# A change to a kernel

A Trainium2 kernel in Tile for eight cores. Each change is traced through the code before it is run; then its result is given, and at the end why.

## The inputs

From the reference program:

~~~python
kernel_name = 'mk_flamingo_gated_d1_seqx_r2_db0393'
~~~

The reference program's inputs, by name, type and shape, before any split over the cores:

~~~text
x: bfloat16 [16, 256, 512]
ctx_1024: bfloat16 [16, 256, 512]
g_xattn: bfloat16 [1]
g_ffn: bfloat16 [1]
L0_xattn_igate_w: bfloat16 [8, 1536]
L0_xattn_igate_b: bfloat16 [8]
L0_xattn_fgate_w: bfloat16 [8, 1536]
L0_xattn_fgate_b: bfloat16 [8]
L0_xattn_ln_scale: bfloat16 [512]
L0_ffn_router_w: bfloat16 [16, 512]
L0_ffn_expert_gate: bfloat16 [16, 512, 256]
L0_ffn_expert_up: bfloat16 [16, 512, 256]
L0_ffn_expert_down: bfloat16 [16, 256, 512]
L0_ffn_shared_gate: bfloat16 [512, 512]
L0_ffn_shared_up: bfloat16 [512, 512]
L0_ffn_shared_down: bfloat16 [512, 512]
~~~

## The kernel

This version passes the check below.

~~~python
from concourse import mybir
import concourse.bass as bass
from concourse.libnrt import PhysicalAddress, get_dma_mask_from_physical, logical_to_physical_core_id
F32 = mybir.dt.float32
F32R = mybir.dt.float32r
BF = mybir.dt.bfloat16
U32 = mybir.dt.uint32
ALU = mybir.AluOpType
ACTF = mybir.ActivationFunctionType
P = 128
D = 512
NH = 8
DH = 64
E = 16
CAP = 64
SL = E * CAP
def input_shard_spec():
    c = ("core_a", "core_b", "hbm")
    return {"x": (c, None, None), "ctx_1024": (c, None, None)}
def kernel(tc, ins, outs):
    nc = tc.nc
    V, S, G, T, SP = nc.vector, nc.scalar, nc.gpsimd, nc.tensor, nc.sync
    out = outs[0]
    ins = {k: v[tuple(slice(None) for _ in v.shape)] for k, v in ins.items()}
    from contextlib import ExitStack
    with ExitStack() as st:
        cp = st.enter_context(tc.sbuf_pool(name="const", bufs=1))
        wp = st.enter_context(tc.sbuf_pool(name="wts", bufs=1))
        pp = st.enter_context(tc.sbuf_pool(name="pers", bufs=1))
        k2 = st.enter_context(tc.sbuf_pool(name="work2", bufs=2))
        wr = st.enter_context(tc.sbuf_pool(name="wrot", bufs=5))
        t3 = st.enter_context(tc.sbuf_pool(name="t3", bufs=8))
        dmp = st.enter_context(tc.sbuf_pool(name="dmp", bufs=11))
        k3 = st.enter_context(tc.sbuf_pool(name="work3", bufs=4))
        k1 = st.enter_context(tc.sbuf_pool(name="work1", bufs=1))
        k4 = st.enter_context(tc.sbuf_pool(name="work4", bufs=4))
        psA = st.enter_context(tc.psum_pool(name="psA", bufs=6))
        psO = st.enter_context(tc.psum_pool(name="psO", bufs=1))
        blk = tc.block(schedule_with_timeline_sim=True)
        blk.__enter__()
        S.preload_act_table_set("natural_log_exp_and_others")
        def bank(dt=F32):
            n = 512 if dt != BF else 1024
            return psA.tile([P, n], dt, name="bk", tag="bk")
        xs = [pp.tile([P, 2, D], BF, name=f"x{b}") for b in range(2)]
        cs_ = [pp.tile([P, 2, D], BF, name=f"c{b}") for b in range(2)]
        graw = k4.tile([16, 3 * D], BF, name="graw", tag="graw", bufs=1)
        rraw = k4.tile([16, D], BF, name="rraw", tag="rraw", bufs=1)
        gbias = cp.tile([P, 16], BF, name="gbias")
        gg = cp.tile([P, 2], BF, name="gg")
        lnsc = k4.tile([P, D], BF, name="lnsc", tag="lnsc", bufs=1)
        def ldx(q, b, i):
            q.dma_start(out=xs[b][:, i, :], in_=ins["x"][b, i * P:(i + 1) * P, :])
        ldx(SP, 0, 0)
        S.dma_start(out=cs_[0][:], in_=ins["ctx_1024"][0].rearrange("(n p) d -> p n d", p=P))
        ldx(SP, 0, 1)
        S.dma_start(out=graw[0:8, :], in_=ins["L0_xattn_igate_w"])
        SP.dma_start(out=graw[8:16, :], in_=ins["L0_xattn_fgate_w"])
        SP.dma_start(out=xs[1][:], in_=ins["x"][1].rearrange("(n p) d -> p n d", p=P))
        SP.dma_start(out=cs_[1][:], in_=ins["ctx_1024"][1].rearrange("(n p) d -> p n d", p=P))
        SP.dma_start(out=gbias[:, 0:8], in_=ins["L0_xattn_igate_b"].unsqueeze(0).broadcast_to([P, 8]))
        SP.dma_start(out=gbias[:, 8:16], in_=ins["L0_xattn_fgate_b"].unsqueeze(0).broadcast_to([P, 8]))
        SP.dma_start(out=rraw[:], in_=ins["L0_ffn_router_w"])
        SP.dma_start(out=lnsc[:], in_=ins["L0_xattn_ln_scale"].unsqueeze(0).broadcast_to([P, D]))
        SP.dma_start(out=gg[:, 0:1], in_=ins["g_xattn"].unsqueeze(0).broadcast_to([P, 1]))
        SP.dma_start(out=gg[:, 1:2], in_=ins["g_ffn"].unsqueeze(0).broadcast_to([P, 1]))
        wsg = wp.tile([P, 4, D], BF, name="wsg")
        wsu = wp.tile([P, 4, D], BF, name="wsu")
        wsd = wp.tile([P, 4, D], BF, name="wsd")
        SP.dma_start(out=wsg[:], in_=ins["L0_ffn_shared_gate"].rearrange("(k p) i -> p k i", p=P))
        SP.dma_start(out=wsu[:], in_=ins["L0_ffn_shared_up"].rearrange("(k p) i -> p k i", p=P))
        def load_pair(pr):
            e = pr * 2
            tg = wr.tile([P, 2, 4, 256], BF, name="weg", tag="weg")
            tu = wr.tile([P, 2, 4, 256], BF, name="weu", tag="weu")
            td = wr.tile([P, 2, 2, D], BF, name="wed", tag="wed")
            SP.dma_start(out=tg[:], in_=ins["L0_ffn_expert_gate"][e:e + 2].rearrange("e (k p) i -> p e k i", p=P))
            SP.dma_start(out=tu[:], in_=ins["L0_ffn_expert_up"][e:e + 2].rearrange("e (k p) i -> p e k i", p=P))
            SP.dma_start(out=td[:], in_=ins["L0_ffn_expert_down"][e:e + 2].rearrange("e (k p) i -> p e k i", p=P))
            return tg, tu, td
        wpair = {pr: load_pair(pr) for pr in range(5)}
        SP.dma_start(out=wsd[:], in_=ins["L0_ffn_shared_down"].rearrange("(k p) i -> p k i", p=P))
        onesf = cp.tile([P, P], F32, name="onesf")
        V.memset(onesf[:], 1.0)
        idf = cp.tile([P, P], F32, name="idf")
        G.affine_select(out=idf[:], in_=onesf[:], pattern=[[1, P]], compare_op=ALU.is_equal, fill=0.0, base=0, channel_multiplier=-1)
        idb = cp.tile([P, P], BF, name="idb")
        V.tensor_copy(out=idb[:], in_=idf[:])
        mhalf = cp.tile([P, 2], F32, name="mhalf")
        V.memset(mhalf[:], -0.5)
        epsc = cp.tile([P, 2], F32, name="epsc")
        V.memset(epsc[:, 0:1], 1e-5)
        V.memset(epsc[:, 1:2], -2.0794415416798357)
        pm1 = cp.tile([P, NH, 2], F32, name="pm1")
        V.memset(pm1[:], -1.0)
        V.memset(pm1[:, :, 0:1], 1.0)
        onesb = cp.tile([P, P], BF, name="onesb")
        V.memset(onesb[:], 1.0)
        mneg = cp.tile([P, P], BF, name="mneg")
        V.memset(mneg[:], 0.0)
        zer = cp.tile([96, 256], F32, name="zer")
        V.memset(zer[:], 0.0)
        trif = cp.tile([P, P], F32, name="trif")
        G.affine_select(out=trif[:], in_=onesf[:], pattern=[[1, P]], compare_op=ALU.is_ge, fill=0.0, base=0, channel_multiplier=-1)
        sel8 = cp.tile([96, NH], F32, name="sel8")
        V.tensor_tensor(out=sel8[:], in0=idf[0:96, 0:8], in1=idf[0:96, 32:40], op=ALU.add)
        V.tensor_tensor(out=sel8[:], in0=sel8[:], in1=idf[0:96, 64:72], op=ALU.add)
        sel = cp.tile([96, NH, P], BF, name="sel")
        S.mul(out=sel[:], in_=sel8[:].unsqueeze(2).broadcast_to([96, NH, P]), mul=-1.0)
        aps = [pp.tile([P, 2, 3, 32], F32, name=f"ap{b}") for b in range(2)]
        for b in range(2):
            V.memset(aps[b][:], 0.0)
        G.affine_select(out=mneg[:], in_=mneg[:], pattern=[[1, P]], compare_op=ALU.is_ge, fill=-1e30, base=0, channel_multiplier=-1)
        trib = cp.tile([P, P], BF, name="trib")
        io16 = cp.tile([P, E], F32, name="io16")
        iot = cp.tile([P, CAP, E], BF, name="iot")
        wT = cp.tile([P, 12, 16], BF, name="wT")
        pw = bank(BF)
        for c in range(12):
            T.transpose(pw[:, c * 16:c * 16 + 16], graw[:, c * P:(c + 1) * P], idb[0:16, 0:16])
        V.tensor_scalar(out=wT[:, 0:4].rearrange("p a b -> p (a b)"), in0=pw[:, 0:64], scalar1=8.0, scalar2=None, op0=ALU.mult)
        V.tensor_copy(out=wT[:, 4:12].rearrange("p a b -> p (a b)"), in_=pw[:, 64:192])
        wrT = cp.tile([P, 4, 16], BF, name="wrT")
        tg2 = cp.tile([P, 2], F32, name="tg2")
        scx = cp.tile([P, D], F32, name="scx")
        def late_consts():
            G.affine_select(out=trib[:], in_=onesb[:], pattern=[[1, P]], compare_op=ALU.is_ge, fill=0.0, base=-1, channel_multiplier=-1)
            G.iota(iot[:], pattern=[[1, CAP], [0, E]], base=1, channel_multiplier=0, allow_small_or_imprecise_dtypes=True)
            G.iota(io16[:], pattern=[[1, E]], base=0, channel_multiplier=0, allow_small_or_imprecise_dtypes=True)
            pw = bank(BF)
            for c in range(4):
                T.transpose(pw[:, c * 16:c * 16 + 16], rraw[:, c * P:(c + 1) * P], idb[0:16, 0:16])
            V.tensor_copy(out=wrT[:].rearrange("p a b -> p (a b)"), in_=pw[:, 0:64])
            S.activation(out=tg2[:], in_=gg[:], func=ACTF.Exp, scale=2.0)
            V.tensor_scalar_add(out=tg2[:], in0=tg2[:], scalar1=1.0)
            V.reciprocal(out=tg2[:], in_=tg2[:])
            V.tensor_scalar(out=tg2[:], in0=tg2[:], scalar1=-2.0, scalar2=1.0, op0=ALU.mult, op1=ALU.add)
            V.tensor_scalar(out=scx[:], in0=lnsc[:], scalar1=tg2[:, 0:1], scalar2=None, op0=ALU.mult)
        def rstd2(mv, act, sixteen=False):
            rs = k4.tile([P, 2], F32, name="rs", tag="rs")
            if act:
                S.activation(out=rs[:], in_=mv[:, :, 1], func=ACTF.Ln, bias=epsc[:, 0:1])
                S.activation(out=rs[:], in_=rs[:], func=ACTF.Exp, scale=-0.5, bias=epsc[:, 1:2] if sixteen else 0.0)
            else:
                V.tensor_scalar(out=rs[:], in0=mv[:, :, 1], scalar1=1e-5, scalar2=None, op0=ALU.add)
                G.tensor_tensor(out=rs[:], in0=rs[:], in1=mhalf[:], op=ALU.pow)
            return rs
        def stats(srcs):
            mv = k4.tile([P, 2, 2], F32, name="mv", tag="mv")
            for i, s in enumerate(srcs):
                stt = k4.tile([P, 6], F32, name="bst", tag="bst")
                V.bn_stats(out=stt[:], in_=s)
                V.bn_aggr(out=mv[:, i, :], in_=stt[:])
            return mv
        st_ = [dict() for _ in range(2)]
        def stage1(b):
            d = st_[b]
            qh = t3.tile([P, 4, 256], BF, name="qh", tag="t3")
            ql = t3.tile([P, 4, 256], BF, name="ql", tag="t3")
            kT = t3.tile([P, 4, 256], BF, name="kT", tag="t3")
            va = pp.tile([P, 2, NH, 66], F32R, name=f"va{b}")
            gt = pp.tile([P, 2, 16], F32, name=f"gt{b}")
            d.update(qh=qh, ql=ql, kT=kT, va=va, gt=gt)
            mv = stats([xs[b][:, i, :] for i in range(2)])
            rs = rstd2(mv, True, True)
            for i in range(2):
                tsl = slice(i * P, (i + 1) * P)
                pk = bank(BF)
                for c in range(4):
                    T.transpose(pk[:, c * P:(c + 1) * P], cs_[b][:, i, c * P:(c + 1) * P], idb[:])
                S.copy(out=kT[:, :, tsl], in_=pk[:, 0:512].rearrange("p (c t) -> p c t", c=4))
            yield
            for i in range(2):
                tsl = slice(i * P, (i + 1) * P)
                q32 = k4.tile([P, D], F32, name="q32", tag="w512")
                V.tensor_scalar(out=q32[:], in0=xs[b][:, i, :], scalar1=mv[:, i, 0:1], scalar2=rs[:, i:i + 1], op0=ALU.subtract, op1=ALU.mult)
                pt = bank()
                for c in range(4):
                    T.transpose(pt[:, c * P:(c + 1) * P], q32[:, c * P:(c + 1) * P], idf[:])
                S.copy(out=qh[:, :, tsl], in_=pt[:].rearrange("p (c t) -> p c t", c=4))
                V.tensor_tensor(out=ql[:, :, tsl], in0=pt[:].rearrange("p (c t) -> p c t", c=4), in1=qh[:, :, tsl], op=ALU.subtract)
                yield
            pg = bank()
            for i in range(2):
                tsl = slice(i * P, (i + 1) * P)
                n = 0
                for (l, w0) in ((kT, 4), (kT, 8), (qh, 0), (ql, 0)):
                    for c in range(4):
                        T.matmul(pg[:, i * 16:i * 16 + 16], lhsT=l[:, c, tsl], rhs=wT[:, w0 + c, :], start=(n == 0), stop=(n == 15))
                        n += 1
            V.tensor_tensor(out=gt[:], in0=pg[:, 0:32].rearrange("p (i g) -> p i g", i=2), in1=gbias[:].unsqueeze(1).broadcast_to([P, 2, 16]), op=ALU.add)
            for i in range(2):
                G.tensor_copy(out=va[:, i, :, 0:64], in_=cs_[b][:, i, :].rearrange("p (h d) -> p h d", h=NH))
                G.tensor_copy(out=va[:, i, :, 64:66], in_=pm1[:])
            yield
        def stage2(b):
            d = st_[b]
            gt = d["gt"]
            f = gt[:, :, 8:16]
            ab = k2.tile([P, 2, 8], F32, name="ab", tag="ab")
            S.activation(out=ab[:], in_=f, func=ACTF.Abs)
            S.activation(out=ab[:], in_=ab[:], func=ACTF.Exp, scale=-1.0)
            S.activation(out=ab[:], in_=ab[:], func=ACTF.Ln, bias=1.0)
            lf = k2.tile([P, 2, 8], F32, name="lf", tag="lf")
            V.scalar_tensor_tensor(out=lf[:], in0=f, scalar=0.0, in1=ab[:], op0=ALU.min, op1=ALU.subtract)
            yield
            pc = bank()
            T.matmul(pc[:, 0:8], lhsT=trif[:], rhs=lf[:, 0, :], start=True, stop=True)
            T.matmul(pc[:, 8:16], lhsT=onesf[:], rhs=lf[:, 0, :], start=True, stop=False)
            T.matmul(pc[:, 8:16], lhsT=trif[:], rhs=lf[:, 1, :], start=False, stop=True)
            csb = k2.tile([P, 2, 8], F32, name="csb", tag="csb")
            ap = aps[b]
            for i in range(2):
                V.tensor_tensor(out=ap[:, i, :, 0:8], in0=gt[:, i, 0:8].unsqueeze(1).broadcast_to([P, 3, 8]),
                                in1=pc[:, i * 8:i * 8 + 8].unsqueeze(1).broadcast_to([P, 3, 8]), op=ALU.subtract)
            pa = bank()
            for i in range(2):
                T.transpose(pa[0:96, i * P:(i + 1) * P], ap[:, i].rearrange("p g h -> p (g h)"), idf[:])
            V.tensor_copy(out=csb[:], in_=pc[:, 0:16].rearrange("p (i h) -> p i h", i=2))
            yield
            M = k1.tile([96, 256], F32, name="M", tag="M")
            V.tensor_tensor_scan(out=M[:], data0=zer[:], data1=pa[0:96, 0:256], initial=-3e38, op0=ALU.add, op1=ALU.max)
            Ms = pp.tile([96, 256], BF, name=f"Ms{b}")
            r1 = k1.tile([96, 256], F32, name="r1", tag="r1")
            hb = k1.tile([96, 256], BF, name="hb", tag="hb")
            hb2 = k1.tile([96, 256], BF, name="hb2", tag="hb2")
            V.tensor_copy(out=hb[:], in_=M[:])
            S.copy(out=Ms[0:32], in_=M[0:32])
            V.tensor_tensor(out=r1[:], in0=M[:], in1=hb[:], op=ALU.subtract)
            S.copy(out=Ms[32:64], in_=r1[32:64])
            V.tensor_copy(out=hb2[64:96], in_=r1[64:96])
            V.tensor_tensor(out=Ms[64:96], in0=r1[64:96], in1=hb2[64:96], op=ALU.subtract)
            d.update(Ms=Ms, ap=ap, Dm=[None] * NH)
            yield
            pm = bank()
            for i in range(2):
                T.transpose(pm[:, i * 8:i * 8 + 8], M[0:8, i * P:(i + 1) * P], idf[0:8, 0:8])
            emx = pp.tile([P, 2, 8], F32, name=f"emx{b}")
            V.tensor_tensor(out=csb[:], in0=csb[:], in1=pm[:, 0:16].rearrange("p (i h) -> p i h", i=2), op=ALU.add)
            S.activation(out=emx[:], in_=csb[:], func=ACTF.Exp, scale=-1.0)
            V.tensor_scalar_add(out=emx[:], in0=emx[:], scalar1=1e-6)
            d.update(emx=emx)
            yield
        def dmat(b, h):
            d = st_[b]
            Ms, ap = d["Ms"], d["ap"]
            Dh = dmp.tile([P, 384], F32, name="Dm", tag="Dm")
            pb = bank()
            T.matmul(pb[:, 0:256], lhsT=sel[:, h, :], rhs=Ms[:, 0:256], start=True, stop=False)
            T.matmul(pb[:, 256:384], lhsT=sel[:, h, :], rhs=Ms[:, 128:256], start=False, stop=False)
            T.matmul(pb[:, 0:128], lhsT=idb[:], rhs=mneg[:], start=False, stop=False)
            T.matmul(pb[:, 256:384], lhsT=idb[:], rhs=mneg[:], start=False, stop=True)
            S.activation(out=Dh[:, 0:256], in_=pb[:, 0:256], func=ACTF.Exp, bias=ap[:, 0, 0, h:h + 1])
            S.activation(out=Dh[:, 256:384], in_=pb[:, 256:384], func=ACTF.Exp, bias=ap[:, 1, 0, h:h + 1])
            d["Dm"][h] = Dh
        def dmats(b):
            for h in range(NH):
                dmat(b, h)
                yield
        def stage3(b, early=False):
            d = st_[b]
            qh, ql, kT, va, emx = (d[k] for k in ("qh", "ql", "kT", "va", "emx"))
            hn = [k4.tile([P, NH, DH], F32, name="hn", tag="w512") for i in range(2)]
            bst = [k4.tile([P, 2, 6], F32, name="bsth", tag="bsth") for i in range(2)]
            for g in range(2):
                o = psO.tile([P, 2, 512], F32, name="po", tag="po")
                for pr in range(2):
                    hs = [g * 4 + pr * 2, g * 4 + pr * 2 + 1]
                    c = hs[0] // 2
                    sc = [bank(), bank()]
                    for (q, fl) in ((qh, 0), (ql, 1)):
                        for s, p0 in ((sc[0], 0), (sc[1], 64)):
                            ps = slice(p0, p0 + 64)
                            T.matmul(s[:, 0:256], lhsT=kT[ps, c, 0:128], rhs=q[ps, c, :], start=(fl == 0), stop=(fl == 1))
                    for (q, fl) in ((qh, 0), (ql, 1)):
                        for s, p0 in ((sc[0], 0), (sc[1], 64)):
                            ps = slice(p0, p0 + 64)
                            T.matmul(s[:, 256:384], lhsT=kT[ps, c, 128:256], rhs=q[ps, c, 128:256], start=(fl == 0), stop=(fl == 1))
                    if not early:
                        dmat(b, hs[0])
                        dmat(b, hs[1])
                    for j, h in enumerate(hs):
                        C = k3.tile([P, 384], F32R, name="C", tag="C")
                        V.tensor_tensor(out=C[:], in0=sc[j][:, 0:384], in1=d["Dm"][h][:], op=ALU.mult)
                        os = slice((h % 4) * 66, (h % 4) * 66 + 66)
                        T.matmul(o[:, 0, os], lhsT=C[:, 0:128], rhs=va[:, 0, h, :], start=True, stop=True)
                        T.matmul(o[:, 1, os], lhsT=C[:, 128:256], rhs=va[:, 0, h, :], start=True, stop=False)
                        T.matmul(o[:, 1, os], lhsT=C[:, 256:384], rhs=va[:, 1, h, :], start=False, stop=True)
                        yield
                ov = o[:, :, 0:264].rearrange("p i (h d) -> p i h d", h=4)
                den = k4.tile([P, 2, 4], F32, name="den", tag="den")
                V.scalar_tensor_tensor(out=den[:], in0=ov[:, :, :, 64], scalar=1e-6, in1=emx[:, :, g * 4:g * 4 + 4], op0=ALU.add, op1=ALU.max)
                V.scalar_tensor_tensor(out=den[:], in0=ov[:, :, :, 65], scalar=1e-6, in1=den[:], op0=ALU.add, op1=ALU.max)
                V.reciprocal(out=den[:], in_=den[:])
                for i in range(2):
                    V.tensor_tensor(out=hn[i][:, g * 4:g * 4 + 4, :], in0=ov[:, i, :, 0:64], in1=den[:, i].unsqueeze(2).broadcast_to([P, 4, 64]), op=ALU.mult)
                for i in range(2):
                    V.bn_stats(out=bst[i][:, g, :], in_=hn[i][:, g * 4:g * 4 + 4, :].rearrange("p h d -> p (h d)"))
                yield
            d["x1"] = [pp.tile([P, D], F32, name=f"x1{b}{i}") for i in range(2)]
            hf = [hn[i][:].rearrange("p h d -> p (h d)") for i in range(2)]
            mv = k4.tile([P, 2, 2], F32, name="mv", tag="mv")
            for i in range(2):
                V.bn_aggr(out=mv[:, i, :], in_=bst[i][:])
            rs = rstd2(mv, b == 0)
            for i in range(2):
                V.scalar_tensor_tensor(out=hf[i], in0=hf[i], scalar=mv[:, i, 0:1], in1=scx[:], op0=ALU.subtract, op1=ALU.mult)
            yield
            for i in range(2):
                V.scalar_tensor_tensor(out=d["x1"][i][:], in0=hf[i], scalar=rs[:, i:i + 1], in1=xs[b][:, i, :], op0=ALU.mult, op1=ALU.add)
            yield
        def stage4(b):
            d = st_[b]
            xh = t3.tile([P, 4, 256], BF, name="xh", tag="t3")
            xl = t3.tile([P, 4, 256], BF, name="xl", tag="t3")
            xnb = [pp.tile([P, D], BF, name=f"xnb{b}{i}") for i in range(2)]
            Pm = [k2.tile([P, CAP, E], BF, name="Pm", tag="Pm") for i in range(2)]
            Pw = [k2.tile([P, E, CAP], BF, name="Pw", tag="Pw") for i in range(2)]
            d.update(xh=xh, xnb=xnb, Pm=Pm, Pw=Pw)
            mv = stats([d["x1"][i][:] for i in range(2)])
            rs = rstd2(mv, b == 0)
            yield
            for i in range(2):
                tsl = slice(i * P, (i + 1) * P)
                xn = k4.tile([P, D], F32, name="xn", tag="w512")
                V.tensor_scalar(out=xn[:], in0=d["x1"][i][:], scalar1=mv[:, i, 0:1], scalar2=rs[:, i:i + 1], op0=ALU.subtract, op1=ALU.mult)
                G.tensor_copy(out=xnb[i][:], in_=xn[:])
                pt = bank()
                for c in range(4):
                    T.transpose(pt[:, c * P:(c + 1) * P], xn[:, c * P:(c + 1) * P], idf[:])
                S.copy(out=xh[:, :, tsl], in_=pt[:].rearrange("p (c t) -> p c t", c=4))
                V.tensor_tensor(out=xl[:, :, tsl], in0=pt[:].rearrange("p (c t) -> p c t", c=4), in1=xh[:, :, tsl], op=ALU.subtract)
                yield
            pl = bank()
            for i in range(2):
                tsl = slice(i * P, (i + 1) * P)
                n = 0
                for l in (xh, xl):
                    for c in range(4):
                        T.matmul(pl[:, i * 16:i * 16 + 16], lhsT=l[:, c, tsl], rhs=wrT[:, c, :], start=(n == 0), stop=(n == 7))
                        n += 1
            lg = k2.tile([P, 2, E], F32, name="lg", tag="lg")
            V.tensor_copy(out=lg[:], in_=pl[:, 0:32].rearrange("p (i e) -> p i e", i=2))
            mx = k2.tile([P, 2, 8], F32, name="mx", tag="mx")
            ix = k2.tile([P, 2, 8], U32, name="ix", tag="ix")
            for i in range(2):
                V.max_with_indices(out_max=mx[:, i], out_indices=ix[:, i], in_=lg[:, i])
            ixf = k2.tile([P, 2, 2], F32, name="ixf", tag="ixf")
            V.tensor_copy(out=ixf[:], in_=ix[:, :, 0:2])
            oh = k2.tile([P, 2, 2, E], BF, name="oh", tag="oh")
            V.tensor_tensor(out=oh[:].rearrange("p i k e -> p (i k) e"), in0=io16[:].unsqueeze(1).broadcast_to([P, 4, E]),
                            in1=ixf[:].rearrange("p i k -> p (i k)").unsqueeze(2).broadcast_to([P, 4, E]), op=ALU.is_equal)
            Mk = k2.tile([P, 2, E], BF, name="Mk", tag="Mk")
            V.tensor_tensor(out=Mk[:], in0=oh[:, :, 0], in1=oh[:, :, 1], op=ALU.add)
            pr = bank()
            T.matmul(pr[:, 0:16], lhsT=trib[:], rhs=Mk[:, 0, :], start=True, stop=True)
            T.matmul(pr[:, 16:32], lhsT=onesb[:], rhs=Mk[:, 0, :], start=True, stop=False)
            T.matmul(pr[:, 16:32], lhsT=trib[:], rhs=Mk[:, 1, :], start=False, stop=True)
            df = k2.tile([P, 2], F32, name="df", tag="df")
            V.tensor_tensor(out=df[:], in0=mx[:, :, 0], in1=mx[:, :, 1], op=ALU.subtract)
            S.activation(out=df[:], in_=df[:], func=ACTF.Tanh, scale=0.5)
            pos = k2.tile([P, 2, E], BF, name="pos", tag="pos")
            V.scalar_tensor_tensor(out=pos[:], in0=pr[:, 0:32].rearrange("p (i e) -> p i e", i=2), scalar=1.0, in1=Mk[:], op0=ALU.add, op1=ALU.mult)
            for i in range(2):
                V.tensor_tensor(out=Pm[i][:], in0=iot[:],
                                in1=pos[:, i].unsqueeze(1).broadcast_to([P, CAP, E]), op=ALU.is_equal)
            yield
            w1 = k2.tile([P, 2, 2], F32, name="w1", tag="w1")
            V.tensor_scalar(out=w1[:, :, 0], in0=df[:], scalar1=0.5, scalar2=0.5, op0=ALU.mult, op1=ALU.add)
            V.tensor_scalar(out=w1[:, :, 1], in0=df[:], scalar1=-0.5, scalar2=0.5, op0=ALU.mult, op1=ALU.add)
            wo = k2.tile([P, 2, 2, E], F32, name="wo", tag="wo")
            V.tensor_tensor(out=wo[:].rearrange("p i k e -> p (i k) e"), in0=oh[:].rearrange("p i k e -> p (i k) e"),
                            in1=w1[:].rearrange("p i k -> p (i k)").unsqueeze(2).broadcast_to([P, 4, E]), op=ALU.mult)
            wg = k2.tile([P, 2, E], BF, name="wg", tag="wg")
            V.tensor_tensor(out=wg[:], in0=wo[:, :, 0], in1=wo[:, :, 1], op=ALU.add)
            for i in range(2):
                G.tensor_tensor(out=Pw[i][:].rearrange("p e s -> p s e"), in0=Pm[i][:], in1=wg[:, i].unsqueeze(1).broadcast_to([P, CAP, E]), op=ALU.mult)
            yield
        def shared_up(b):
            d = st_[b]
            xh = d["xh"]
            ash = t3.tile([P, 4, 256], BF, name="ash", tag="t3")
            d["ash"] = ash
            for c0 in range(0, 4):
                gu = bank()
                for j, w in enumerate((wsg, wsu)):
                    for k in range(4):
                        T.matmul(gu[:, j * 256:(j + 1) * 256], lhsT=w[:, k, c0 * P:(c0 + 1) * P], rhs=xh[:, k, :], start=(k == 0), stop=(k == 3))
                sg = k4.tile([P, 256], BF, name="sg", tag="sg")
                S.activation(out=sg[:], in_=gu[:, 0:256], func=ACTF.Silu)
                V.tensor_tensor(out=ash[:, c0, :], in0=sg[:], in1=gu[:, 256:512], op=ALU.mult)
                yield
        def stage5(b, mine, order, evac):
            d = st_[b]
            xnb, Pm, Pw, ash = (d[k] for k in ("xnb", "Pm", "Pw", "ash"))
            xg = pp.tile([P, 4, SL], BF, name="xg", tag="xg")
            n = 0
            for s in range(2):
                for c in range(4):
                    pd = bank()
                    for i in range(2):
                        T.matmul(pd[:].rearrange("p (e s) -> p e s", e=8), lhsT=xnb[i][:, c * P:(c + 1) * P], rhs=Pm[i][:].rearrange("p s e -> p e s")[:, s * 8:(s + 1) * 8, :], start=(i == 0), stop=(i == 1))
                    evac(n)(out=xg[:, c, s * 512:(s + 1) * 512], in_=pd[:])
                    n += 1
                    yield
            Gt = pp.tile([P, 2, 8, P], BF, name="Gt", tag="Gt")
            y = pp.tile([P, 8, D], BF, name="y", tag="y")
            def gate_up(pr):
                tgw, tuw, tdw = wpair[pr]
                gu = bank()
                for j, w in enumerate((tgw, tuw)):
                    for e2 in range(2):
                        e = pr * 2 + e2
                        for c in range(2):
                            o0 = j * 256 + e2 * 128 + c * 64
                            for k in range(4):
                                T.matmul(gu[:, o0:o0 + 64], lhsT=w[:, e2, k, c * P:(c + 1) * P], rhs=xg[:, k, e * CAP:(e + 1) * CAP], start=(k == 0), stop=(k == 3))
                sg = k4.tile([P, 256], BF, name="sg", tag="sg")
                S.activation(out=sg[:], in_=gu[:, 0:256], func=ACTF.Silu)
                aT = k4.tile([P, 2, 2, 64], BF, name="aT", tag="aT")
                V.tensor_tensor(out=aT[:].rearrange("p a b c -> p (a b c)"), in0=sg[:], in1=gu[:, 256:512], op=ALU.mult)
                return aT
            def down(pr, aT, n):
                tdw = wpair[pr][2]
                py = bank()
                for c in range(2):
                    for e2 in range(2):
                        T.matmul(py[e2 * 64:(e2 + 1) * 64, :], lhsT=aT[:, e2, c, :], rhs=tdw[:, e2, c, :], start=(c == 0), stop=(c == 1))
                evac(n)(out=y[:, pr, :], in_=py[:])
            groups = [order[i:i + 2] for i in range(0, 8, 2)]
            prev = None
            for gi, gr in enumerate(groups):
                cur = []
                for pr in gr:
                    cur.append((pr, gate_up(pr)))
                    yield
                if gi == 1:
                    for i in range(2):
                        pg = bank(BF)
                        for c in range(8):
                            T.transpose(pg[:, c * P:(c + 1) * P], Pw[i][:].rearrange("p e s -> p (e s)")[:, c * P:(c + 1) * P], idb[:])
                        (S.copy if i else V.tensor_copy)(out=Gt[:, i].rearrange("p c t -> p (c t)"), in_=pg[:])
                        yield
                for n, (pr, aT) in enumerate(prev or []):
                    down(pr, aT, n)
                    yield
                prev = cur
            for n, (pr, aT) in enumerate(prev):
                down(pr, aT, n)
                yield
            for i in range(2):
                o = bank()
                for c in range(4):
                    T.matmul(o[:], lhsT=ash[:, c, i * P:(i + 1) * P], rhs=wsd[:, c, :], start=(c == 0), stop=False)
                for n, c in enumerate(order):
                    T.matmul(o[:], lhsT=Gt[:, i, c, :], rhs=y[:, c, :], start=False, stop=(n == 7))
                V.scalar_tensor_tensor(out=mine[:, i, :], in0=o[:], scalar=tg2[:, 1:2], in1=d["x1"][i][:], op0=ALU.mult, op1=ALU.add)
                yield
        def chain(*gs):
            for g in gs:
                yield from g
        def run(*gs):
            for g in gs:
                for _ in g:
                    pass
        def weave(a, na, b, nb):
            a, b = iter(a), iter(b)
            la = lb = True
            while la or lb:
                for _ in range(na):
                    if la:
                        la = next(a, a) is not a
                for _ in range(nb):
                    if lb:
                        lb = next(b, b) is not b
        mines = [pp.tile([P, 2, D], BF, name=f"mine{b}") for b in range(2)]
        alt = lambda n: (V.tensor_copy if n % 2 else S.copy)
        onA = lambda n: S.copy
        def lz(f, *a):
            yield from f(*a)
        def late():
            late_consts()
            yield
        run(stage1(0))
        weave(stage2(0), 1, lz(stage1, 1), 1)
        weave(stage3(0), 2, chain(late(), lz(stage2, 1)), 1)
        weave(stage4(0), 1, lz(dmats, 1), 2)
        def loads(prs):
            t = {}
            for pr in prs:
                e = pr * 2
                tg = wr.tile([P, 2, 4, 256], BF, name="weg", tag="weg")
                tu = wr.tile([P, 2, 4, 256], BF, name="weu", tag="weu")
                SP.dma_start(out=tg[:], in_=ins["L0_ffn_expert_gate"][e:e + 2].rearrange("e (k p) i -> p e k i", p=P))
                SP.dma_start(out=tu[:], in_=ins["L0_ffn_expert_up"][e:e + 2].rearrange("e (k p) i -> p e k i", p=P))
                t[pr] = (tg, tu)
            for pr in prs:
                e = pr * 2
                td = wr.tile([P, 2, 2, D], BF, name="wed", tag="wed")
                SP.dma_start(out=td[:], in_=ins["L0_ffn_expert_down"][e:e + 2].rearrange("e (k p) i -> p e k i", p=P))
                wpair[pr] = t[pr] + (td,)
        def weave2(a, b, counts):
            b = iter(b)
            for j, _ in enumerate(a):
                for _ in range(counts[j] if j < len(counts) else counts[-1]):
                    next(b, None)
            for _ in b:
                pass
        loads((5, 6, 7))
        weave2(chain(lz(stage3, 1, True), lz(stage4, 1)), chain(lz(shared_up, 0), lz(stage5, 0, mines[0], list(range(8)), onA)), [1] * 10 + [2, 3, 4, 3, 3, 4])
        loads((0, 1, 2))
        run(shared_up(1), stage5(1, mines[1], [3, 4, 5, 6, 7, 0, 1, 2], alt))
        blk.__exit__(None, None, None)
        ev = nc.dram_tensor("evbuf", [2, 8, P, 2 * D], BF, kind="Internal")
        phys = lambda l, nd: PhysicalAddress.from_phys(logical_to_physical_core_id(l, nd, trn_type="TRN2"))
        with tc.collective(replica_groups=[list(range(8))], shared_outs=[ev[b] for b in range(2)], sems=2) as cc:
            for b in range(2):
                mf = mines[b][:].rearrange("p n d -> p (n d)")
                for arm in tc.SwitchCoreId([mybir.EngineType.Pool, mybir.EngineType.SP], n=512):
                    rank = arm.logical % 8
                    base = arm.logical - rank
                    nd = arm.node_id_4
                    dst = logical_to_physical_core_id(base % 128, nd, trn_type="TRN2")
                    if rank:
                        pa = PhysicalAddress.from_phys(dst)
                        mask = get_dma_mask_from_physical(arm.pa.phys, dst)
                        cc.remote_dma(ev[b, rank], mf, remote_sem=cc.sems[b], pid=pa.pnc, routing_id=arm.pa.rid, dma_engine_mask=mask)
                    else:
                        cc.wait_entry_barrier(synchronizes=[ev[b]])
                        tot = 0
                        for r in range(1, 8):
                            src = logical_to_physical_core_id(base % 128 + r, nd, trn_type="TRN2")
                            tot += bin(get_dma_mask_from_physical(src, dst)).count("1")
                        cc.wait_inc(cc.sems[b], tot, acquire=[ev[b]])
                        SP.dma_start(out=out[b].rearrange("(n p) d -> p n d", p=P), in_=mines[b][:])
                        for r in range(1, 8):
                            SP.dma_start(out=out[2 * r + b].rearrange("(n p) d -> p n d", p=P), in_=ev[b, r].rearrange("p (n d) -> p n d", n=2))
~~~

## The check

Each version is built for the chip and then run in the instruction-level simulator with its race detector on. The run must end, and the outputs must be finite and agree with the reference within bounds. A version can fail by a data race, a semaphore race, a deadlock, NaN or inf, wrong values, a read of memory that it has not written, or a refusal by the build. The simulator fills memory that was never written with NaN and refuses most reads of bytes that still belong to an earlier tile. Tile gives a tile its slot at its first write; tiles of one tag take their slots in the order in which the code first writes them, while other ready work may be reordered; a deadlock over slots is found when the kernel is built.

## Change 1, to the kernel above

~~~diff
--- before.py
+++ after.py
@@ -29,7 +29,7 @@
         pp = st.enter_context(tc.sbuf_pool(name="pers", bufs=1))
         k2 = st.enter_context(tc.sbuf_pool(name="work2", bufs=2))
         wr = st.enter_context(tc.sbuf_pool(name="wrot", bufs=5))
-        t3 = st.enter_context(tc.sbuf_pool(name="t3", bufs=8))
+        t3 = st.enter_context(tc.sbuf_pool(name="t3", bufs=7))
         dmp = st.enter_context(tc.sbuf_pool(name="dmp", bufs=11))
         k3 = st.enter_context(tc.sbuf_pool(name="work3", bufs=4))
         k1 = st.enter_context(tc.sbuf_pool(name="work1", bufs=1))
@@ -153,6 +153,8 @@
                 V.bn_aggr(out=mv[:, i, :], in_=stt[:])
             return mv
         st_ = [dict() for _ in range(2)]
+        cmax = pp.tile([P, 2], F32, name="cmax")
+        cint = pp.tile([1, 1], mybir.dt.int32, name="cint")
         def stage1(b):
             d = st_[b]
             qh = t3.tile([P, 4, 256], BF, name="qh", tag="t3")
@@ -311,7 +313,7 @@
             yield
         def stage4(b):
             d = st_[b]
-            xh = t3.tile([P, 4, 256], BF, name="xh", tag="t3")
+            xh = pp.tile([P, 4, 256], BF, name="xh", tag="xh")
             xl = t3.tile([P, 4, 256], BF, name="xl", tag="t3")
             xnb = [pp.tile([P, D], BF, name=f"xnb{b}{i}") for i in range(2)]
             Pm = [k2.tile([P, CAP, E], BF, name="Pm", tag="Pm") for i in range(2)]
@@ -356,26 +358,81 @@
             T.matmul(pr[:, 0:16], lhsT=trib[:], rhs=Mk[:, 0, :], start=True, stop=True)
             T.matmul(pr[:, 16:32], lhsT=onesb[:], rhs=Mk[:, 0, :], start=True, stop=False)
             T.matmul(pr[:, 16:32], lhsT=trib[:], rhs=Mk[:, 1, :], start=False, stop=True)
+            T.matmul(pr[:, 32:48], lhsT=onesb[:], rhs=Mk[:, 0, :], start=True, stop=False)
+            T.matmul(pr[:, 32:48], lhsT=onesb[:], rhs=Mk[:, 1, :], start=False, stop=True)
             df = k2.tile([P, 2], F32, name="df", tag="df")
             V.tensor_tensor(out=df[:], in0=mx[:, :, 0], in1=mx[:, :, 1], op=ALU.subtract)
             S.activation(out=df[:], in_=df[:], func=ACTF.Tanh, scale=0.5)
-            pos = k2.tile([P, 2, E], BF, name="pos", tag="pos")
+            pos = pp.tile([P, 2, E], BF, name=f"pos{b}")
             V.scalar_tensor_tensor(out=pos[:], in0=pr[:, 0:32].rearrange("p (i e) -> p i e", i=2), scalar=1.0, in1=Mk[:], op0=ALU.add, op1=ALU.mult)
             for i in range(2):
                 V.tensor_tensor(out=Pm[i][:], in0=iot[:],
                                 in1=pos[:, i].unsqueeze(1).broadcast_to([P, CAP, E]), op=ALU.is_equal)
             yield
+            V.reduce_max(out=cmax[:, b:b + 1], in_=pr[:, 32:48], axis=mybir.AxisListType.X)
             w1 = k2.tile([P, 2, 2], F32, name="w1", tag="w1")
             V.tensor_scalar(out=w1[:, :, 0], in0=df[:], scalar1=0.5, scalar2=0.5, op0=ALU.mult, op1=ALU.add)
             V.tensor_scalar(out=w1[:, :, 1], in0=df[:], scalar1=-0.5, scalar2=0.5, op0=ALU.mult, op1=ALU.add)
             wo = k2.tile([P, 2, 2, E], F32, name="wo", tag="wo")
             V.tensor_tensor(out=wo[:].rearrange("p i k e -> p (i k) e"), in0=oh[:].rearrange("p i k e -> p (i k) e"),
                             in1=w1[:].rearrange("p i k -> p (i k)").unsqueeze(2).broadcast_to([P, 4, E]), op=ALU.mult)
-            wg = k2.tile([P, 2, E], BF, name="wg", tag="wg")
+            wg = pp.tile([P, 2, E], BF, name=f"wg{b}")
+            d.update(pos=pos, wg=wg)
             V.tensor_tensor(out=wg[:], in0=wo[:, :, 0], in1=wo[:, :, 1], op=ALU.add)
             for i in range(2):
                 G.tensor_tensor(out=Pw[i][:].rearrange("p e s -> p s e"), in0=Pm[i][:], in1=wg[:, i].unsqueeze(1).broadcast_to([P, CAP, E]), op=ALU.mult)
             yield
+        def extra_round(b):
+            d = st_[b]
+            xnb, pos, wg = d["xnb"], d["pos"], d["wg"]
+            Pm = [t3.tile([P, CAP, E], BF, name="xPm", tag="t3") for i in range(2)]
+            Pw = [t3.tile([P, E, CAP], BF, name="xPw", tag="t3") for i in range(2)]
+            V.tensor_scalar(out=pos[:], in0=pos[:], scalar1=float(-CAP), scalar2=None, op0=ALU.add)
+            for i in range(2):
+                V.tensor_tensor(out=Pm[i][:], in0=iot[:], in1=pos[:, i].unsqueeze(1).broadcast_to([P, CAP, E]), op=ALU.is_equal)
+                V.tensor_tensor(out=Pw[i][:].rearrange("p e s -> p s e"), in0=Pm[i][:], in1=wg[:, i].unsqueeze(1).broadcast_to([P, CAP, E]), op=ALU.mult)
+            xg = pp.tile([P, 4, SL], BF, name="xg", tag="xg")
+            Gt = pp.tile([P, 2, 8, P], BF, name="Gt", tag="Gt")
+            y = pp.tile([P, 8, D], BF, name="y", tag="y")
+            for s in range(2):
+                for c in range(4):
+                    pd = bank()
+                    for i in range(2):
+                        T.matmul(pd[:].rearrange("p (e s) -> p e s", e=8), lhsT=xnb[i][:, c * P:(c + 1) * P], rhs=Pm[i][:].rearrange("p s e -> p e s")[:, s * 8:(s + 1) * 8, :], start=(i == 0), stop=(i == 1))
+                    V.tensor_copy(out=xg[:, c, s * 512:(s + 1) * 512], in_=pd[:])
+            for i in range(2):
+                pg = bank(BF)
+                for c in range(8):
+                    T.transpose(pg[:, c * P:(c + 1) * P], Pw[i][:].rearrange("p e s -> p (e s)")[:, c * P:(c + 1) * P], idb[:])
+                V.tensor_copy(out=Gt[:, i].rearrange("p c t -> p (c t)"), in_=pg[:])
+            for e in range(E):
+                tg = t3.tile([P, 4, 256], BF, name="xtg", tag="t3")
+                tu = t3.tile([P, 4, 256], BF, name="xtu", tag="t3")
+                td = t3.tile([P, 2, D], BF, name="xtd", tag="t3")
+                SP.dma_start(out=tg[:], in_=ins["L0_ffn_expert_gate"][e].rearrange("(k p) i -> p k i", p=P))
+                SP.dma_start(out=tu[:], in_=ins["L0_ffn_expert_up"][e].rearrange("(k p) i -> p k i", p=P))
+                SP.dma_start(out=td[:], in_=ins["L0_ffn_expert_down"][e].rearrange("(k p) i -> p k i", p=P))
+                gu = bank()
+                for j, w in enumerate((tg, tu)):
+                    for c in range(2):
+                        o0 = j * 128 + c * 64
+                        for k in range(4):
+                            T.matmul(gu[:, o0:o0 + 64], lhsT=w[:, k, c * P:(c + 1) * P], rhs=xg[:, k, e * CAP:(e + 1) * CAP], start=(k == 0), stop=(k == 3))
+                sg = k4.tile([P, 256], BF, name="sg", tag="sg")
+                S.activation(out=sg[:, 0:128], in_=gu[:, 0:128], func=ACTF.Silu)
+                aT = k4.tile([P, 2, 2, 64], BF, name="aT", tag="aT")
+                V.tensor_tensor(out=aT[:, 0].rearrange("p b c -> p (b c)"), in0=sg[:, 0:128], in1=gu[:, 128:256], op=ALU.mult)
+                py = bank()
+                q = slice((e % 2) * 64, (e % 2) * 64 + 64)
+                for c in range(2):
+                    T.matmul(py[q, :], lhsT=aT[:, 0, c, :], rhs=td[:, c, :], start=(c == 0), stop=(c == 1))
+                V.tensor_copy(out=y[q, e // 2, :], in_=py[q, :])
+            for i in range(2):
+                o = bank()
+                for c in range(8):
+                    T.matmul(o[:], lhsT=Gt[:, i, c, :], rhs=y[:, c, :], start=(c == 0), stop=(c == 7))
+                acc = mines[0][:, i, :] if b == 0 else d["x1"][i][:]
+                V.scalar_tensor_tensor(out=acc, in0=o[:], scalar=tg2[:, 1:2], in1=acc, op0=ALU.mult, op1=ALU.add)
         def shared_up(b):
             d = st_[b]
             xh = d["xh"]
@@ -508,9 +565,15 @@
                 pass
         loads((5, 6, 7))
         weave2(chain(lz(stage3, 1, True), lz(stage4, 1)), chain(lz(shared_up, 0), lz(stage5, 0, mines[0], list(range(8)), onA)), [1] * 10 + [2, 3, 4, 3, 3, 4])
+        V.tensor_tensor(out=cint[:], in0=cmax[0:1, 0:1], in1=cmax[0:1, 1:2], op=ALU.max)
+        blk.__exit__(None, None, None)
+        cnt = nc.values_load(cint[0:1, 0:1], min_val=0, max_val=256)
+        with tc.If(cnt > CAP):
+            with tc.For_i(0, 3, 1):
+                for b in range(2):
+                    extra_round(b)
         loads((0, 1, 2))
         run(shared_up(1), stage5(1, mines[1], [3, 4, 5, 6, 7, 0, 1, 2], alt))
-        blk.__exit__(None, None, None)
         ev = nc.dram_tensor("evbuf", [2, 8, P, 2 * D], BF, kind="Internal")
         phys = lambda l, nd: PhysicalAddress.from_phys(logical_to_physical_core_id(l, nd, trn_type="TRN2"))
         with tc.collective(replica_groups=[list(range(8))], shared_outs=[ev[b] for b in range(2)], sems=2) as cc:
~~~

### Trace

1. Hunks in order.
   - The `t3` pool goes from 8 to 7 slots of 2048 B.
   - `cmax` [P,2] F32 and `cint` [1,1] int32 are new in `pers`.
   - `xh` moves from tag `t3` to tag `xh` in `pers`, which has one slot.
   - `pr` gains columns 32:48 and two matmuls. `pos` and `wg` move to per-`b` tiles in `pers`. A `reduce_max` of `pr[:, 32:48]` is added after a yield.
   - `extra_round` is new. It uses `t3`, `xg`, `Gt`, `y`, `sg`, `aT`, banks, SP loads, and writes into `mines[0]` or `x1`.
   - `blk.__exit__` moves up, ahead of a register load, `tc.If(cnt > CAP)` and a `For_i` of three trips. `loads((0, 1, 2))`, `shared_up(1)` and `stage5(1)` now follow the block.

2. Space, in bytes per partition, small tiles rounded to 32.
   - const 10560; wts 12288; pers 56448; work2 10432; wrot 5·12288 = 61440; t3 16384; dmp 11·1536 = 16896; work3 6144; work1 3072; work4 18176. The sum before is 211840.
   - The change adds `xh` 2048, removes one `t3` slot of 2048, moves `pos`/`wg` (256 out, 256 in), and adds 32 + 32 for `cmax` and `cint`. The new sum is 211904.
   - The Trainium skill's SBUF page gives about 208 KiB usable, 212992 B. It fits by about 1,000 B.

3. Do seven `t3` slots suffice? First writes in order: kT0, qh0, ql0, kT1, qh1, ql1, xl0 fill all seven. `ash0` is eighth and needs a slot of batch 0. kT0, qh0 and ql0 are last read in `stage3(0)`, which ran out before the `weave2`. xl1 is ninth and takes another of those three; ash1 comes after `stage5(0)` has released ash0. No holder waits on a later requester, so no slot cycle appears.

4. Does the single `xh` slot close a cycle? xh1 is first written by `S.copy(out=xh[:, :, tsl]...)` in `stage4(1)`, and xh0 is last read by `shared_up(0)`. In `weave2`, `stage3(1)` has 5 + 5 + 2 = 12 yields. By the start of `stage4(1)` the other chain has advanced 10 + 2 + 3 = 15 steps, and `shared_up(0)` has only 4. Every xh0 reader is written before the first write of xh1, and none depends on `stage4(1)`. xh1 then stays live until `shared_up(1)`, and `extra_round` never allocates that tag.

5. Do the new matmuls damage `pr`? `start=True` at columns 32:48 clears the written bits of the whole bank. The groups at 0:16 and 16:32 have already issued their last matmuls, and matmuls complete in program order, so their data stand. The new group adds 256 tokens through ones: an exact count per expert, replicated on all partitions. The `reduce_max` holds the bank past one yield but depends only on these matmuls, so it can always release it. Its F32 output fills all 128 rows of one `cmax` column.

6. Who writes `cint` before it is read? Both `cmax` columns are written, b=0 in `stage4(0)` and b=1 in `stage4(1)`, both exhausted by `weave2`. The `max` reads two operands starting on partition 0, so the different-quadrant hang on VectorE is not met. Small integers convert to int32 exactly, and the count lies within 0..256.

7. If the branch is taken, is the arithmetic right? `pos` is rank plus one for chosen experts and 0 otherwise, at most 256, exact in bf16. Trip 0 subtracts 64, so `pos` values 65..128 match `iot` 1..64. The middle trip covers 129..192, the last 193..256. Unchosen entries become −64, −128, −192 and match nothing. `stage4` built the first `Pm` from the unmodified `pos`, and `Pm` is never rebuilt outside, so the in-place change is harmless.

8. Slots inside the branch. At entry the `t3` tiles of both batches are finished: qh1, ql1, kT1 with `stage3(1)`, xl1 with `stage4(1)`, ash0 with `stage5(0)`. xPm×2 and xPw×2 take 4, and the first xtg, xtu, xtd take 3: exactly 7. Expert 1 needs a slot again; xPm and xPw are done after the `xg` and `Gt` copies, so slots free. All shapes are 2048 B. `xg`, `Gt`, `y` of `stage5(0)` are finished, and those of `stage5(1)` come later.

9. Uninitialised bytes inside the branch? `sg[:, 0:128]` and `aT[:, 0]` are written and only those parts read. `py[q, :]` is written and read on the same 64 partitions, starting at 0 or 64. `y[q, e // 2, :]` over 16 experts fills all eight columns on both halves. `gu` uses columns 0..255. Nothing unwritten is read.

10. Accumulation targets. For b=0, `mines[0]` was completed by `stage5(0)`. For b=1, `x1` is added to before `stage5(1)` reads it in its final `scalar_tensor_tensor`. `xnb` was taken from the unmodified `x1`, so routing is unaffected. Each trip adds `tg2[:, 1:2]` times its own share.

11. Does moving the block end strand `loads((0, 1, 2))`? The resident pairs are 3, 4, 5, 6, 7 in five slots. Pair 0 must take pair 3's slot, whose last reader is in `stage5(1)`, written after the loads. Before the change this was solved by scheduling other ready work while the SP loads lacked a slot. Now it must happen outside `tc.block`. Tile still schedules by priority and holds back only the instruction lacking a slot. `gate_up(3)`, `gate_up(4)` and their `down` calls need neither pair 0, 1 nor 2, since `order` begins 3, 4, 5, 6, 7. They share the straight-line region with the loads, so the slots come free. What the scheduler does differently without `schedule_with_timeline_sim` is not printed.

12. Live tiles across the branch include xh1, xnb1, Pm/Pw of batch 1, five weight pairs and `mines[0]`. The pools were entered before `blk`, and `mines` already outlived it, so leaving the block early does not drop them. The loop's back edge is a full barrier, covering the carried `pos`.

13. Weighing. No certain fault was found. The riskiest points are the slot wait of `loads((0, 1, 2))` outside the block, closed by the order `[3, 4, 5, 6, 7, 0, 1, 2]`, and the new control flow around live tiles. If the count never exceeds 64, the branch is skipped and the results match the earlier version. The forecast is a pass, with a build-time deadlock or refusal as the main alternative.

Verdict before the run: it passes the check (chance of passing: 70 in 100).

### Result

The version passed the check.

## Why change 1 passed

A near version deadlocked:

~~~text
concourse.bass_interp.DeadlockException: Deadlock detected!
Tile xPm_1564 (needed by I-1551, BassTileConditionalBlock from kernel.py::571) is waiting for a slot of tag 't3' of pool 't3' (bufs=8); only 1 of that tag's slots is held (by xh_1163), but this control-flow block can't start until as many are free as its body uses.
If the tiles on a line above must be live at the same time, raise bufs= for their tag or give some of them another tag.
Core 0, ins I-2724, BassTileConditionalBlock from kernel.py::579 deadlocked waiting for instruction I-2713, InstTensorScalarPtr from kernel.py::435 to complete in instruction I-2724
[cut]
~~~

From that version to this one:

~~~diff
--- before.py
+++ after.py
@@ -30,5 +30,5 @@
         k2 = st.enter_context(tc.sbuf_pool(name="work2", bufs=2))
         wr = st.enter_context(tc.sbuf_pool(name="wrot", bufs=5))
-        t3 = st.enter_context(tc.sbuf_pool(name="t3", bufs=8))
+        t3 = st.enter_context(tc.sbuf_pool(name="t3", bufs=7))
         dmp = st.enter_context(tc.sbuf_pool(name="dmp", bufs=11))
         k3 = st.enter_context(tc.sbuf_pool(name="work3", bufs=4))
@@ -314,5 +314,5 @@
         def stage4(b):
             d = st_[b]
-            xh = t3.tile([P, 4, 256], BF, name="xh", tag="t3")
+            xh = pp.tile([P, 4, 256], BF, name="xh", tag="xh")
             xl = t3.tile([P, 4, 256], BF, name="xl", tag="t3")
             xnb = [pp.tile([P, D], BF, name=f"xnb{b}{i}") for i in range(2)]
@@ -573,9 +573,6 @@
                 for b in range(2):
                     extra_round(b)
-        blk = tc.block(schedule_with_timeline_sim=True)
-        blk.__enter__()
         loads((0, 1, 2))
         run(shared_up(1), stage5(1, mines[1], [3, 4, 5, 6, 7, 0, 1, 2], alt))
-        blk.__exit__(None, None, None)
         ev = nc.dram_tensor("evbuf", [2, 8, P, 2 * D], BF, kind="Internal")
         phys = lambda l, nd: PhysicalAddress.from_phys(logical_to_physical_core_id(l, nd, trn_type="TRN2"))
~~~

The change was most likely to break on slots of tag `t3` at `with tc.If(cnt > CAP)`. The deciding rule comes from the message: a control-flow block "can't start until as many are free as its body uses".

`extra_round` uses `t3` for `xPm`, `xPw`, `xtg`, `xtu` and `xtd`. Four tiles plus the first expert's three make seven, and fifteen more experts follow, so the body evidently claims the whole tag.

In the near version `xh` was also a `t3` tile. Batch 1's `xh` is written in `stage4(1)` before the branch and read in `shared_up(1)` after it. One of eight slots was therefore held, by `xh_1163`. The block needed that slot, while its release lay behind the block. The second message line is the other half of the cycle: the later block, which holds `shared_up(1)`, waits for an instruction that seems to be the last of `extra_round`. The repair also drops that later `tc.block`; the first message line does not name it, and no run shown tests its removal alone.

The line that prevents this is `xh = pp.tile([P, 4, 256], BF, name="xh", tag="xh")`. Every `t3` tile written before the branch (`qh`, `ql`, `kT`, `xl`, `ash` of batch 0) then has its last read before it, so all seven slots come free. The body never allocates tag `xh`.

`bufs=7` pays for the move. Eight slots plus the new `xh` would total 213952 bytes, above the about 212,800 usable; not run.

On a chip. No chip run of this version is shown, and a pass in the simulator leaves that open.

The trace in hindsight. The forecast was right. Steps 4 and 8 decided it: `xh1` outlives the branch in a tag that `extra_round` never allocates, and every `t3` tile is finished at entry.

The list in step 12 leaves out `x1` of batch 1, which `stage5(1)` reads after the branch. The recount gives the same 211904 bytes, about 1,000 spare, 12 yields of `stage3(1)` and 15 steps of the other chain.

Step 13 ranked the slot wait of `loads((0, 1, 2))` and the new control flow around live tiles as riskiest; the near run points at the second, at `t3` across the branch. The trace never stated that a block starts only when its body's slots are free. Step 11 rested on unprinted scheduler behaviour; the pass settles that doubt for this build, as it does step 12's live tiles. Whether the simulated inputs took the branch is not shown.

To carry over. When a control-flow block is added to a Tile kernel, list the tiles live across it and compare their pool tags with those its body allocates. A tile whose last reader has to wait for the block must not hold a slot that has to be free before the body can start.
